# A change to a kernel

A Trainium2 kernel in Tile for eight cores. Each change is traced through the code before it is run; then its result is given, and at the end why.

## The inputs

From the reference program:

~~~python
kernel_name = 'mk_cond_seq_d2_seqx_r4_29cc88'
~~~

The reference program's inputs, by name, type and shape, before any split over the cores:

~~~text
x: bfloat16 [2, 1024, 288]
cond_1152: bfloat16 [2, 288]
L0_cond_P: bfloat16 [288, 64]
L0_cond_W: bfloat16 [2016, 288]
L0_cond_b: bfloat16 [2016]
L1_cond_qkv_w: bfloat16 [288, 864]
L1_cond_qkv_b: bfloat16 [864]
L1_cond_proj_w: bfloat16 [288, 288]
L1_cond_proj_b: bfloat16 [288]
L1_cond_fc1_w: bfloat16 [288, 1152]
L1_cond_fc1_b: bfloat16 [1152]
L1_cond_fc2_w: bfloat16 [1152, 288]
L1_cond_fc2_b: bfloat16 [288]
L1_cond_ada_w: bfloat16 [288, 1728]
L1_cond_ada_b: bfloat16 [1728]
~~~

## The kernel

This version passes the check below. Parts that the changes do not touch are left out, as marked.

~~~python
import numpy as np
from concourse import mybir
import concourse.bass as bass
F32 = mybir.dt.float32
BF = mybir.dt.bfloat16
FH = mybir.dt.float16
FR = mybir.dt.float32r
OP = mybir.AluOpType
AF = mybir.ActivationFunctionType
AX = mybir.AxisListType
NSQ = 3
N_CHOL = 4
N_FAST = 7
N_SWEEP = 10
ADA = (0, 480, 960, 1248)
BIG = 2.0 ** 100
SHIFT = 20.0
SCALE = 18 ** -0.5
LN_SET = "natural_log_exp_and_others"
GELU_SET = "gelu_and_others"
FLIM = 6 * 128 - 0.5
def input_shard_spec():
    return {"x": ("core_a", None, None), "cond_1152": ("core_a", None)}
def _pack(parts, dtype=np.float32):
    off, cols = {}, 0
    for k, v in parts.items():
        off[k] = (cols, v.shape[0], v.shape[1])
        cols += v.shape[1]
    arr = np.zeros((max(v.shape[0] for v in parts.values()), cols), np.float32)
    for k, v in parts.items():
        o, r, w = off[k]
        arr[:r, o:o + w] = v
    return arr, off
# ... lines 34 to 65 left out
def kernel(tc, ins, outs):
    import ml_dtypes
    nc = tc.nc
    V, S, G, T = nc.vector, nc.scalar, nc.gpsimd, nc.tensor
# ... lines 70 to 76 left out
    with tc.sbuf_pool(name="sb", bufs=1) as sp, tc.sbuf_pool(name="wk", bufs=3) as wk, \
            tc.psum_pool(name="pp", bufs=1) as pp, tc.tile_pool(name="dram", bufs=1, space=bass.MemoryType.DRAM) as dp:
        def ps(tag, shape, dt=F32, bufs=1):
            return pp.tile(list(shape), dt, tag=tag, name=tag + "t", bufs=bufs)
        def small(shape, dt=F32):
            return pp.tile(list(shape), dt, tag="s", name="st", bufs=2)
# ... lines 83 to 85 left out
        Pt = sp.tile([96, 3, 64], BF, name="Pt")
        dma(Pt[:], ins["L0_cond_P"][:, :].rearrange("(c p) d -> p c d", p=96))
        ca = sp.tile([64, a_arr.shape[1]], F32, name="ca")
        dma2(ca[:], adram[:, :])
        cc_ = sp.tile([96, 3], BF, name="cc_")
        dma(cc_[:], ins["cond_1152"][0, :].rearrange("(c p) -> p c", p=96))
        cstc = sp.tile([128, c_arr.shape[1]], BF, name="cstc")
        dma2(cstc[:], cdram[:, :])
        cb = sp.tile([128, b_arr.shape[1]], F32, name="cb")
# ... lines 95 to 98 left out
        xA = sp.tile([128, 2, 288], BF, name="xA")
        dma(xA[:], x0.rearrange("(j k p) f -> j p k f", j=4, k=2)[bass.ds(j, 1)].rearrange("o p k f -> (o p) k f"))
        Wt = sp.tile([126, 16, 288], BF, name="Wt")
        wsrc = ins["L0_cond_W"][:, :].rearrange("(p i) f -> p i f", i=16)
        dma(Wt[:, 0:8, :], wsrc[:, 0:8, :])
        aw = sp.tile([96, 3, 1728], BF, name="aw")
# ... lines 105 to 107 left out
        ab = sp.tile([1, 1728], BF, name="ab")
        dma(ab[:], ins["L1_cond_ada_b"][:].unsqueeze(0))
        dma(Wt[:, 8:16, :], wsrc[:, 8:16, :])
        bt = sp.tile([126, 16], BF, name="bt")
        dma(bt[:], ins["L0_cond_b"][:].rearrange("(p i) -> p i", i=16))
        W16 = sp.tile([96, 3, 896], FH, name="W16")
        G.memset(W16[:, :, 864:896], 0.0)
        mIJ = sp.tile([126, 2, 16, 64], FH, name="mIJ")
        dma(mIJ[:].rearrange("p a i n -> p (a i n)"), hdram[:, :])
        qkb = sp.tile([65, 864], BF, name="qkb")
        dma(qkb[64:65, :], ins["L1_cond_qkv_b"][:].unsqueeze(0))
        xB = sp.tile([128, 2, 288], BF, name="xB")
        xbv = x0.rearrange("(h j rh t) f -> j rh h t f", h=16, j=4, rh=2, t=8)
        for rh in range(2):
            dma(xB[:, rh, :], xbv[bass.ds(j, 1), rh].rearrange("o h t f -> (o h) t f"))
        pw = sp.tile([96, 3, 288], BF, name="pw")
        dma(pw[:], ins["L1_cond_proj_w"][:, :].rearrange("(c p) n -> p c n", p=96))
        rows = sp.tile([1, 2, 288], BF, name="rows")
        dma(rows[:, 0, :], ins["L1_cond_proj_b"][:].unsqueeze(0))
        dma(rows[:, 1, :], ins["L1_cond_fc2_b"][:].unsqueeze(0))
        f2 = sp.tile([128, 9, 288], BF, name="f2")
        dma(f2[:], ins["L1_cond_fc2_w"][:, :].rearrange("(m p) n -> p m n", p=128))
        f1 = sp.tile([97, 3, 1152], BF, name="f1")
        dma(f1[0:96], ins["L1_cond_fc1_w"][:, :].rearrange("(c p) n -> p c n", p=96))
        dma(f1[96:97, 2, :], ins["L1_cond_fc1_b"][:].unsqueeze(0))
        def CA(name):
            o, r, w = a_off[name]
            return ca[0:r, o:o + w]
        def CC(name):
            o, r, w = c_off[name]
            return cstc[0:r, o:o + w]
        cbr = sp.tile([128, 132], FR, name="cbr")
        stk, nstk = cbr[:, 0:64], cbr[:, 64:128]
        sel = sp.tile([128, 4], FH, name="sel")
        selb = sp.tile([128, 2, 128], FH, name="selb")
# ... lines 143 to 145 left out
        def const(val, name, shape=(128, 1), dt=F32, eng=V):
            t_ = sp.tile(list(shape), dt, name=name)
            eng.memset(t_[:], val)
            return t_
        car = sp.tile([64, 4, 64], FR, name="car")
        i3r, im3r, identr, negIr = (car[:, k, :] for k in range(4))
        sil = sp.tile([126, 288], F32, name="sil")
        dg = sp.tile([96, 3, 96], FR, name="dg")
        onesb = const(1.0, "onesb", (128, 128), BF)
        onesr = sp.tile([96, 128], FR, name="onesr")
# ... lines 156 to 163 left out
        def tl(shape, dt, name):
            if name not in cache:
                cache[name] = sp.tile(list(shape), dt, name=name)
            return cache[name]
# ... lines 168 to 172 left out
        vd = dp.tile([64, 1152], BF, name="vd")
        Vn = sp.tile([128, 2, 16, 18], BF, name="Vn")
        onesh = const(1.0, "onesh", (65, 1), FH, G)
        Tq = sp.tile([65, 1536], FH, name="Tq")
        G.memset(Tq[:], 0.0)
        W16p = sp.tile([96, 3, 1024], FH, name="W16p")
        V.memset(W16p[:], 0.0)
        d0 = sp.tile([64, 65], F32, name="d0")
        dn = d0[:, 64:65]
        XT = sp.tile([64, 64], F32, name="XT")
        XTb = sp.tile([64, 64], FH, name="XTb")
        PTf = sp.tile([64, 64], F32, name="PTf")
        dcol = sp.tile([64, 1], F32, name="dcol")
        adT = sp.tile([96, 18], F32, name="adT")
        EXT = sp.tile([64, 1153], FH, name="EXT")
        G0 = sp.tile([64, 1153], FH, name="G0")
        RTI = sp.tile([64, 64], F32, name="RTI")
        xAT = sp.tile([96, 3, 256], BF, name="xAT")
        xBT = sp.tile([96, 3, 256], BF, name="xBT")
        xcT = sp.tile([96, 3, 256], FH, name="xcT")
        sumx = sp.tile([128, 320], F32, name="sumx")
        msq = sp.tile([128, 320], F32, name="msq")
        zt = sp.tile([64, 512], FH, name="zt")
        gate = sp.tile([128, 2, 288], F32, name="gate")
        grow = sp.tile([1, 2, 288], BF, name="grow")
        S.copy(car[:].rearrange("p a b -> p (a b)"), ca[:, 0:256])
        def tq3(p0, p1, a):
            return Tq[p0:p1, 512 * a:512 * a + 512].rearrange("p (h d) -> p h d", d=32)[:, :, 0:18]
        for c in range(3):
            G.tensor_copy(W16p[:, c, :].rearrange("p (h d) -> p h d", d=32)[:, :, 0:18], W16[:, c, 0:576].rearrange("p (h d) -> p h d", d=18))
        def chain():
            P2 = sp.tile([96, 3, 64], BF, name="P2")
# ... lines 205 to 219 left out
            St_ = sp.tile([64, 64], FR, name="St_")
            V.tensor_tensor(St_[:], Gn[:], im3, OP.add)
            TX = wk.tile([64, 128], FR, name="TX")
# ... lines 223 to 225 left out
            for it in range(N_CHOL):
                FT = wk.tile([64, 64], FR, name="FT")
                V.tensor_tensor(FT[:], St, mch, OP.mult)
                if it < N_CHOL - 1:
                    if it > 0:
                        Smt = wk.tile([64, 64], FR, name="Sm")
                        V.tensor_copy(Smt[:], St)
                        Sm = Smt[:]
                        TXn = wk.tile([64, 128], FR, name="TX")
                        V.tensor_copy(TXn[:, 64:128], sp2[:, 64:128])
                        TX = TXn
# ... lines 237 to 246 left out
                else:
                    TX = wk.tile([64, 128], FR, name="TX")
# ... lines 249 to 252 left out
            XT0 = sp.tile([64, 64], F32, name="XT0")
# ... lines 254 to 260 left out
            YX = sp.tile([64, 128], F32, name="YX")
# ... lines 262 to 277 left out
            QQ = tl([64, 128], F32, "QQ")
            V.scalar_tensor_tensor(QQ[:, 0:64], q1[:, 0:64], 0.5, CA("mhI"), OP.mult, OP.add)
            V.tensor_scalar(QQ[:, 64:128], q1[:, 64:128], 0.5, None, OP.mult)
            QQr = sp.tile([64, 128], FR, name="QQr")
# ... lines 282 to 286 left out
            for it in range(N_SWEEP + 1):
# ... lines 288 to 291 left out
                mp = wk.tile([64, 1], F32, name="mp")
                junk = wk.tile([64, 64], F32, name="junk")
# ... lines 294 to 296 left out
                uh = wk.tile([64, 1], F32, name="uh")
                V.scalar_tensor_tensor(uh[:], mp[:], -0.5, mp[:], OP.is_ge, OP.add)
                Uo = wk.tile([64, 64], dt_, name="Uo" + "er"[fast])
                V.tensor_tensor(Uo[:], rs[:, 0:64], negM1, OP.mult)
                rec = wk.tile([64, 1], F32, name="rec")
                V.reciprocal(rec[:], uh[:])
                LT = wk.tile([64, 64], dt_, name="LT" + "er"[fast])
# ... lines 304 to 317 left out
        def D(pe=0.0, ops=(), tags="", hold=False, dep=True):
            return pe, [(o[0], float(o[1:])) for o in ops], tags, hold, dep
        zrs, xcfs, done = [], [], set()
        def wait(*names):
            return names
        def th_p():
            yield D(0.3, ["A.2", "A.38"], "M")
            ptp = ps("M", (64, 288), BF)
# ... lines 326 to 333 left out
            pm = sp.tile([96, 64], F32, name="pm")
# ... lines 335 to 341 left out
        Pc = sp.tile([96, 3, 64], F32, name="Pc")
        sc = sp.tile([96, 3, 3], F32, name="sc")
        cTb = sp.tile([96, 3], BF, name="cTb")
        cT = sc[:, 2, :]
        vI = sp.tile([126, 16, 64], FH, name="vI")
        vt = sp.tile([126, 16], F32, name="vt")
        VD = (1, 3, 5, 7, 9, 11, 13, 15)
        VP = (0, 2, 4, 6, 8, 10, 12, 14)
# ... lines 350 to 358 left out
            sib = ps("K", (126, 288))
# ... lines 360 to 362 left out
        def th_dve():
            yield wait("sil")
            for i in VD:
                yield D(0, ["D.37"], dep=False)
                pv = wk.tile([126, 288], BF, name="pv")
                V.scalar_tensor_tensor(pv[:], Wt[:, i, :], 1.0, sil[:], OP.mult, OP.mult, accum_out=vt[:, i:i + 1])
            done.add("vd")
        def th_pool():
            yield wait("sil")
            for i in VP:
                yield D(0, ["G.7", "A.43"], dep=(i == VP[-1]))
                pr = wk.tile([126, 288], F32, name="pr")
                G.tensor_tensor(pr[:], Wt[:, i, :], sil[:], OP.mult)
                pj_ = wk.tile([126, 288], BF, name="pj_")
                S.activation(pj_[:], pr[:], AF.Copy, accum_out=vt[:, i:i + 1])
            done.add("vp")
        def th_e():
            yield wait("vd", "vp")
            yield D(0, ["G.23"])
            G.tensor_copy(cbr[:], cb[:])
# ... lines 383 to 385 left out
            for k in range(2):
                q4 = slice(4 * k, 4 * k + 4)
                yield D(0, ["G.57"], dep=False)
                G.tensor_tensor(vI[:, q4, :], mIJ[:, 0, q4, :], vt[:, q4].unsqueeze(2).broadcast_to([126, 4, 64]), OP.mult)
            yield wait("vi")
            yield D(0.22, [], "E", True, False)
            Aps = ps("E", (128, 64))
# ... lines 393 to 405 left out
            B1 = sp.tile([64, 64], FR, name="B1")
# ... lines 407 to 410 left out
            B2 = sp.tile([64, 64], FR, name="B2")
# ... lines 412 to 416 left out
            B3 = sp.tile([64, 64], FR, name="B3")
            B4 = tl([64, 64], FR, "B4")
            B4s = sp.tile([64, 64], FR, name="B4s")
# ... lines 420 to 422 left out
            pl = sp.tile([64, 4, 64], FR, name="pl")
# ... lines 424 to 434 left out
            eos = sp.tile([64, 128], F32, name="eos")
            S.copy(eos[:], eo[:])
            RR = wk.tile([64, 2, 64], FR, name="RR")
            G.tensor_tensor(RR[:, 0, :], eos[:, 0:64], eos[:, 64:128], OP.add)
            G.tensor_tensor(RR[:, 1, :], eos[:, 0:64], eos[:, 64:128], OP.subtract)
            for k in range(NSQ):
# ... lines 441 to 445 left out
                if k < NSQ - 1:
                    RR = wk.tile([64, 2, 64], FR, name="RR")
# ... lines 448 to 451 left out
        def th_vi():
            yield wait("vt")
            for k in range(4):
                yield D(0, ["A.28"])
                for i in (8 + 2 * k, 9 + 2 * k):
                    S.activation(vI[:, i, :], mIJ[:, 0, i, :], AF.Copy, scale=vt[:, i:i + 1])
            done.add("vi")
        xsq = sp.tile([96, 3, 256], BF, name="xsq")
        def sums(src, dst, tag):
            sm = ps(tag, (128, 320))
            for c in range(3):
                if c:
                    yield D(0.27, ["A.32"] if c == 2 else [], tag, c < 2, c == 2)
                for q in range(4):
                    T.matmul(sm[32 * q:32 * q + 32, 0:64], onesb[0:96, 0:32], src[:, c, 64 * q:64 * q + 64],
                             start=(c == 0), stop=False, skip_group_check=True)
                T.matmul(sm[:, 64:320], onesb[0:96, 0:128], src[:, c, :], start=False, stop=(c == 2), skip_group_check=True)
            S.activation(dst[:], sm[:], AF.Copy, scale=1.0 / 288)
        def th_x():
# ... lines 471 to 481 left out
            xcf = sp.tile([96, 3, 256], F32, name="xcf")
# ... lines 483 to 487 left out
        def th_z():
            yield wait("xat")
            yield D(0.22, [], "Q", True, False)
            zp = ps("Q", (64, 256))
            for c in range(3):
                if c:
                    yield D(0.22, ["A.36"] if c == 2 else [], "Q", c < 2, c == 2)
                T.matmul(zp[:], Pt[:, c, :], xAT[:, c, :], start=(c == 0), stop=(c == 2))
            zr = sp.tile([64, 256], FH, name="zr")
            S.activation(zr[:], zp[:], AF.Copy, scale=dn)
            zrs.append(zr)
            done.add("zr")
        def th_sq():
            yield wait("xc")
            for c in range(3):
                yield D(0, ["A.26"])
                S.activation(xsq[:, c, :], xAT[:, c, :], AF.Square)
            yield D(0.27, [], "K", True, False)
            yield from sums(xsq, msq, "K")
            done.add("sq")
        shc = sp.tile([96, 3], F32, name="shc")
        adr = sp.tile([128, 480], FH, name="adr")
        def th_a():
            yield wait("c")
            yield D(0, ["A.1"])
            S.copy(sel[:], cb[:, 128:132])
            ar = ps("E", (128, 480))
            for c in range(4):
                for hf in range(2):
                    end = c == 3 and hf == 1
                    yield D(0.27, ["A.5"] if end else [], "E", not end, end)
                    for n in range(4):
                        lhs = cTb[:, c:c + 1].broadcast_to([96, 32]) if c < 3 else onesb[0:1, 0:32]
                        c0 = ADA[n] + 240 * hf
                        rhs = aw[:, c, c0:c0 + 240] if c < 3 else ab[:, c0:c0 + 240]
                        T.matmul(ar[32 * n:32 * n + 32, 240 * hf:240 * hf + 240], lhs, rhs, start=(c == 0 and hf == 0), stop=(c == 3),
                                 skip_group_check=True)
            S.copy(adr[:], ar[:])
            done.add("adr")
            yield wait("xc")
            ks = (3, 4, 5, 0, 1, 2, 9, 10, 11, 12, 13, 14)
            for i0 in (0, 4, 8):
                yield D(0.2, ["A1.4"] if i0 == 8 else [], "M", i0 < 8, i0 == 8)
                if i0 == 0:
                    ac_ = ps("M", (96, 18, 2))
                for k in ks[i0:i0 + 4]:
                    n = k // 5 if k < 13 else 3
                    c0 = 96 * k - ADA[n]
                    T.matmul(ac_[:, k, :], adr[:, c0:c0 + 96], sel[:, n:n + 1].broadcast_to([128, 2]),
                             start=True, stop=True, skip_group_check=True)
            one = onesf[0:96]
            S.activation(adT[:, 3:6], ac_[:, 3:6, 0], AF.Identity, bias=one)
# ... lines 540 to 546 left out
            Pcm = sp.tile([96, 3, 65], FH, name="Pcm")
            G.tensor_tensor(Pcm[:, :, 0:64], Pc[:], adT[:, 3:6].unsqueeze(2).broadcast_to([96, 3, 64]), OP.mult)
            G.tensor_copy(Pcm[:, :, 64], adT[:, 0:3])
            for a in range(3):
                yield D(0.22, [], "M", True, False)
                pwp = ps("M", (65, 288))
# ... lines 553 to 562 left out
        def th_g():
            yield wait("xt", "zr")
            yield D(0.21, ["A.26"], "M")
            z2 = ps("M", (64, 256))
            T.matmul(z2[:], XTb[:], zrs[0][:], start=True, stop=True)
            S.copy(zt[:, 0:256], z2[:])
            for o, w in ((1152, 1), (864, 288), (0, 288), (288, 288), (576, 288)):
                if o < 864:
                    yield wait("ext%d" % (o // 288))
                yield D(0.02 + 0.22 * w / 288, ["A.37"], "M")
                xe = ps("M", (64, 288))
                T.matmul(xe[:, 0:w], XTb[:], EXT[:, o:o + w], start=True, stop=True)
                S.copy(G0[:, o:o + w], xe[:, 0:w])
            done.add("g")
        accs = [None] * 3
        def th_acc(a):
            yield wait(*(["xct", "sil", "zr"] + ["sq"] * (a == 1) + ["post"] * (a == 2)))
            if a == 2:
                for c in range(3):
                    for m in range(2):
                        yield D(0.24, [], "EM", True, False)
                        if c == 0 and m == 0:
                            accs[2] = [ps("E", (128, 288)), ps("M", (128, 288))]
                        T.matmul(accs[2][m][:], xcT[:, c, 128 * m:128 * m + 128], W16[:, c, 576:864], start=(c == 0), stop=False)
                return
            for hb in range(4):
                for c in range(3):
                    yield D(0.22, [], "QK"[a], True, False)
                    if hb == 0 and c == 0:
                        accs[a] = ps("QK"[a], (128, 1024))[:]
                    T.matmul(acc(a, hb), heads(W16p[:, c, :], a, hb), xcT[:, c, :], start=(c == 0 and hb % 2 == 0), stop=False, skip_group_check=True)
        def acc(a, hb):
            return accs[a][:, 256 * hb:256 * hb + 256]
        def heads(w, a, hb):
            return w[:, 32 * (16 * a + 4 * hb):32 * (16 * a + 4 * hb) + 128]
        def th_b():
            for rh in range(2):
                yield D(0.32, ["A.5"], "M")
                tp = ps("M", (96, 3, 128))
                for c in range(3):
                    T.matmul(tp[:, c, :], xB[:, rh, 96 * c:96 * c + 96], identb, start=True, stop=True)
                S.copy(xBT[:, :, 128 * rh:128 * rh + 128], tp[:])
            zp = None
            for c in range(3):
                yield D(0.22, ["A.36"] if c == 2 else [], "M", c < 2, c == 2)
                zp = ps("M", (64, 256)) if c == 0 else zp
                T.matmul(zp[:], Pt[:, c, :], xBT[:, c, :], start=(c == 0), stop=(c == 2))
            zr = tl([64, 256], FH, "zrb")
            S.activation(zr[:], zp[:], AF.Copy, scale=dn)
            yield wait("xt")
            yield D(0.21, ["A.26"], "M")
            z2 = ps("M", (64, 256))
            T.matmul(z2[:], XTb[:], zr[:], start=True, stop=True)
            S.copy(zt[:, 256:512], z2[:])
            done.add("b")
        def th_ck():
            yield wait("chain")
            negI, negM1 = CA("negI"), CA("negM1")
            rse, mpe, QQ, FTe_ = cache["rse"], cache["mpe"], cache["QQ"], cache["FTe"]
            rs = rse
            for it in range(3):
                yield D(0, ["D.9" if it < 2 else "D.2"])
                mp = wk.tile([64, 1], F32, name="mp")
                junk = wk.tile([64, 64], F32, name="junk")
# ... lines 627 to 629 left out
                uh = wk.tile([64, 1], F32, name="uh")
                V.scalar_tensor_tensor(uh[:], mp[:], -0.5, mp[:], OP.is_ge, OP.add)
                Uo = wk.tile([64, 64], F32, name="Uoe")
                V.tensor_tensor(Uo[:], rs[:, 0:64], negM1, OP.mult)
                rec = wk.tile([64, 1], F32, name="rec")
                V.reciprocal(rec[:], uh[:])
                LT = wk.tile([64, 64], F32, name="LTe")
# ... lines 637 to 645 left out
        def th_gate():
            yield wait("adr")
            for k, n, c0 in ((0, 1, 576), (1, 3, 1440)):
                yield D(0, ["G.3"])
                G.tensor_copy(selb[:, k, :], cb[:, 128 + n:129 + n].broadcast_to([128, 128]))
                yield D(0.24, ["A.37"], "E")
                gp = ps("E", (128, 288))
                T.matmul(gp[:], selb[:, k, :], adr[:, c0 - ADA[n]:c0 - ADA[n] + 288], start=True, stop=True)
                S.copy(gate[:, k, :], gp[:])
            done.add("gate")
        def th_fold():
            yield wait("gate", "e")
            yield D(0, ["G1.8"])
            G.tensor_tensor(pw[:], pw[:], gate[0:96, 0:1, :].broadcast_to([96, 3, 288]), OP.mult)
            yield D(0, ["G1.2"])
            G.tensor_tensor(grow[:], rows[:], gate[0:1], OP.mult)
            for m in range(0, 9, 3):
                yield D(0, ["G1.8"])
                G.tensor_tensor(f2[:, m:m + 3], f2[:, m:m + 3], gate[:, 1:2, :].broadcast_to([128, 3, 288]), OP.mult)
        import itertools
        sched = tc.manual_schedule(engines={mybir.EngineType.PE, mybir.EngineType.DVE, mybir.EngineType.Activation, mybir.EngineType.Pool})
        sched.__enter__()
        HOP, SLACK = 0.2, 0.1
        free = {"P": 3.0, "D": 3.9, "A": 3.6, "G": 3.0}
        when, held, tagfree = {}, {}, {}
        threads = []
        class Th:
            def __init__(self, name, gen, start):
                self.name, self.gen, self.ready, self.names = name, gen, start, ()
                self.step()
            def step(self):
                self.d = next(self.gen, None)
                while self.d is not None and isinstance(self.d[0], str):
                    self.names, self.d = self.d, next(self.gen, None)
                if self.d is None:
                    threads.remove(self) if self in threads else None
            def plan(self):
                if not all(n in when for n in self.names):
# ... lines 684 to 702 left out
            def run(self, p):
# ... lines 704 to 716 left out
                for n in done - old:
                    when[n] = fin
        def fill(ds, dend, pstart, until=None):
            while until is None or any(th.name in until for th in threads):
                best, low = None, None
                for th in threads:
                    p = th.plan()
                    if p is None or p[0] > pstart:
                        continue
                    if "P" in p[2] and p[2]["P"] > pstart + SLACK:
                        continue
                    if "D" in p[2] and p[2]["D"] > ds + SLACK + 0.25 * (th.name == "e"):
                        continue
                    if th.name in ("k0", "k1", "v"):
                        if low is None or p[0] < low[1][0] - 0.15:
                            low = th, p
                    elif best is None or p[0] < best[1][0] - 0.25:
                        best = th, p
                if low is not None and (best is None or low[1][2]["P"] < best[1][0] - 0.05):
                    best = low
                if best is None:
                    return
                best[0].run(best[1])
        for nm, gen, t0_ in (("s", th_s(), 3.8), ("x", th_x(), 5.6), ("e", th_e(), 11.0), ("vi", th_vi(), 11.0), ("a", th_a(), 8.6), ("p", th_p(), 4.4), ("dv", th_dve(), 7.9),
                             ("po", th_pool(), 7.9), ("z", th_z(), 6.0), ("g", th_g(), 10.0),
                             ("gate", th_gate(), 22.0), ("sq", th_sq(), 20.0), ("k0", th_acc(0), 14.0), ("k1", th_acc(1), 14.0), ("b", th_b(), 24.0),
                             ("fold", th_fold(), 19.0), ("v", th_acc(2), 14.0)):
            threads.append(Th(nm, gen, t0_))
# ... lines 745 to 749 left out
        while True:
            dv, pe, tail = cd
            ds = max(cr, free["D"])
            fill(ds, ds + dv, max(ds + dv + HOP, free["P"]))
            ds = max(cr, free["D"])
            pst = max(ds + dv + HOP, free["P"])
# ... lines 756 to 762 left out
            for n in done - old:
                when[n] = cr + 0.4
            plog.append(round(cr, 2))
        FAR = 1.0e6
        when["chain"] = cr + 0.7
        threads.insert(0, Th("ck", th_ck(), 0.0))
        fill(FAR, FAR, FAR, ("e",))
        print("planned", plog, {n: round(t, 1) for n, t in when.items()}, "left", [th.name for th in threads], free)
        def leftover(name):
            th = ([t_ for t_ in threads if t_.name == name] + [None])[0]
            while th is not None and th.d is not None:
                p = th.plan()
                assert p is not None, name
                th.run(p)
                yield
        RTD = sp.tile([64, 64], FH, name="RTD")
        V.tensor_scalar(RTD[:], RTI[:], dcol[:], None, OP.mult)
        zD = tl([65, 512], FH, "zD")
        V.tensor_scalar(zD[0:64, 0:256], zt[:, 0:256], dcol[:], None, OP.mult)
        for _ in range(6):
            fill(FAR, FAR, free["P"] + 0.1, ("k1", "sq", "g"))
        t0 = small([64, 1])
        T.matmul(t0[:], RTD[:], G0[:, 1152:1153], start=True, stop=True)
        Tm = sp.tile([64, 1], FH, name="Tm")
        V.tensor_copy(Tm[:], t0[:])
        for _ in range(6):
            fill(FAR, FAR, free["P"] + 0.1, ("k1", "sq", "g"))
        mps = small([128, 320])
        for q in range(4):
            T.matmul(mps[32 * q:32 * q + 32, 0:64], Tm[:].broadcast_to([64, 32]), zD[0:64, 64 * q:64 * q + 64],
                     start=True, stop=False, skip_group_check=True)
        T.matmul(mps[:, 64:320], Tm[:].broadcast_to([64, 128]), zD[0:64, 0:256], start=False, stop=True, skip_group_check=True)
        mean = sp.tile([128, 320], F32, name="mean")
        V.scalar_tensor_tensor(mean[:], mps[:], 1.0 / 288, sumx[:], OP.mult, OP.add)
        m2 = sp.tile([128, 320], F32, name="m2")
        V.tensor_tensor(m2[:], mean[:], mean[:], OP.mult)
        fill(FAR, FAR, FAR, ("sq", "g", "a", "ck", "b"))
        for a in range(3):
            t2 = small([64, 288])
            T.matmul(t2[:], RTD[:], G0[:, 288 * a:288 * a + 288], start=True, stop=True)
            S.copy(tq3(0, 64, a), t2[:].rearrange("p (h d) -> p h d", d=18))
        fill(FAR, FAR, FAR, ("k0", "k1", "gate"))
        when["post"] = 0
        sched.__exit__(None, None, None)
        sched = tc.manual_schedule(engines={mybir.EngineType.PE})
        sched.__enter__()
        var = sp.tile([128, 320], F32, name="var")
        V.tensor_tensor(var[:], msq[:], m2[:], OP.subtract)
        V.tensor_scalar(var[:], var[:], 0.0, None, OP.max)
        lnv = sp.tile([128, 320], F32, name="lnv")
        S.activation(lnv[:], var[:], AF.Ln, bias=eps[:])
        S.activation(zD[64:65, 0:256], lnv[64:65, 64:320], AF.Exp, scale=0.5)
        rst2 = sp.tile([128, 2, 64], F32, name="rst2")
        rstq = sp.tile([128, 256], F32, name="rstq")
        S.activation(rstq[:], lnv[:, 64:320], AF.Exp, scale=-1.0, bias=lnsc[:])
        for n_ in ("gate", "fold"):
            for _ in leftover(n_):
                pass
        vacc = leftover("v")
        for _ in vacc:
            pass
        G.tensor_tensor(zD[0:64, 256:512], zt[:, 256:512], dcol[:].broadcast_to([64, 256]), OP.mult)
        Tx = sp.tile([64, 288], FH, name="Tx")
        def correct(a):
            for hb in range(4):
                T.matmul(acc(a, hb), heads(Tq[:], a, hb), zD[:, 0:256], start=False, stop=True, skip_group_check=True)
        qT = sp.tile([128, 2, 8, 16, 4], FH, name="qT")
        kT = sp.tile([128, 2, 8, 16, 4], FH, name="kT")
        vT = sp.tile([128, 2, 8, 16, 4], BF, name="vT")
        qo, ko, vo = [t_[:].rearrange("p r b h t -> p r h b t") for t_ in (qT, kT, vT)]
        def rb(i, rh, n=16):
            return rst2[:, i, 32 * rh:32 * rh + 32].rearrange("p (b t) -> p b t", b=8).unsqueeze(1).broadcast_to([128, n, 8, 4])
        def stds():
            S.activation(vT[:].rearrange("p r b h t -> p (r b) h t"), lnv[:, 0:64].rearrange("p (n t) -> p n t", n=16).unsqueeze(2).broadcast_to([128, 16, 16, 4]),
                         AF.Exp, scale=0.5)
        def evac(a, q, i):
            src = accs[a].rearrange("p (h n) -> p h n", n=256)[32 * i:32 * i + 18, :, 64 * q:64 * q + 64].rearrange("p h (n t) -> p h n t", t=4)
            dst = (qT, kT)[a][32 * q:32 * q + 18].rearrange("p r b (hb i) t -> p i hb (r b) t", i=4)[:, i]
            if a == 0:
                V.tensor_tensor(dst, src, rstq[32 * i:32 * i + 18, 64 * q:64 * q + 64].rearrange("p (n t) -> p n t", t=4).unsqueeze(1).broadcast_to([18, 4, 16, 4]), OP.mult)
            else:
                S.copy(dst, src)
        for m in range(2):
            T.matmul(accs[2][m][:], zD[:, 128 * m:128 * m + 128], tq3(0, 65, 2), start=False, stop=True)
        scol = small([128, 2])
        for m in range(2):
            T.matmul(scol[:, m:m + 1], zD[64:65, 128 * m:128 * m + 128], onesh[64:65, :], start=True, stop=True, skip_group_check=True)
        rcol = sp.tile([128, 2], F32, name="rcol")
        V.reciprocal(rcol[:], scol[:])
        for m in range(2):
            V.tensor_scalar(Vn[:, m], accs[2][m][:].rearrange("p (h d) -> p h d", d=18), rcol[:, m:m + 1], None, OP.mult)
        for m in range(2):
            for t in range(4):
                nc.sync.dma_start(out=vd[:].rearrange("(m n g) (k t d) -> m t (n g) k d", m=2, g=2, t=4, d=18)[m, t],
                                  in_=Vn[:, m].rearrange("(n t) h d -> t n h d", t=4)[t])
        for m in range(2):
            nc.sync.dma_start(out=Vt[:, 2 * m:2 * m + 2, :, :, 0:18].rearrange("p q r s d -> p (q r s) d"),
                              in_=vd[:].flatten().rearrange("(m n e d) -> m e n d", m=2, e=128, d=18)[m])
        correct(0)
        correct(1)
        def blk(t, q, rh, b, n):
            return t[32 * q:32 * q + n, rh, b].rearrange("p h t -> p (h t)")
        Pe = sp.tile([128, 2, 4, 4, 64], BF, name="Pe")
        sc_ = [ps("E", (128, 512))[:], ps("M", (128, 512))[:]]
        def expo(q):
            S.activation(Pe[:, :, q].rearrange("p r s n -> p r (s n)"), sc_[q].rearrange("p (r n) -> p r n", r=2), AF.Exp, bias=shift[:])
        for q in range(4):
            for i in range(4):
                evac(0, q, i)
                evac(1, q, i)
            if q == 2:
                t_ = ps("Q", (128, 1024))
                sc_ += [t_[:, 0:512], t_[:, 512:1024]]
            for g_ in range(2):
                T.matmul(sc_[q][64 * g_:64 * g_ + 64, :], mk[32 * q:32 * q + 5, :], mq[32 * q:32 * q + 5, :].unsqueeze(1).broadcast_to([5, 8, 64]),
                         start=True, stop=False, skip_group_check=True)
            for rh in range(2):
                for s in range(4):
                    for g_ in range(2):
                        o = sc_[q][64 * g_:64 * g_ + 64, 256 * rh + 64 * s:256 * rh + 64 * s + 64]
                        T.matmul(o, blk(kT, q, rh, 2 * s + g_, 18), blk(qT, q, rh, 2 * s + g_, 18), start=False, stop=True, skip_group_check=True)
            if q:
                expo(q - 1)
        expo(3)
        gdm = sp.tile([1, 1], F32, name="gdm")
        S.activation(gdm[:], Pe[0:1, 1, 3, 3, 63:64], AF.Gelu)
        t2 = small([64, 288])
        T.matmul(t2[:], RTD[:], G0[:, 864:1152], start=True, stop=True)
        S.copy(Tx[:], t2[:])
        sched.__exit__(None, None, None)
        On = sp.tile([128, 2, 16, 18], BF, name="On")
        mine = sp.tile([128, 2, 288], BF, name="mine")
        x2 = sp.tile([128, 2, 288], F32, name="x2")
        every = sp.tile([128, 2, 8, 288], BF, name="every")
        def half(rh):
            pj = ps("QK"[rh], (128, 288))
            rden = tl([128, 2, 16], F32, "rden")[:, rh]
            for g_ in range(2):
                pv_ = ps("EM"[g_], (128, 320))
                for q in range(4):
                    for s in range(4):
                        c0 = 20 * (4 * q + s)
                        T.matmul(pv_[64 * g_:64 * g_ + 64, c0:c0 + 19], Pe[64 * g_:64 * g_ + 64, rh, q, s, :], Vt[64 * g_:64 * g_ + 64, q, rh, s, 0:19],
                                 start=True, stop=True, skip_group_check=True)
                ov_ = pv_[64 * g_:64 * g_ + 64, :].rearrange("p (b d) -> p b d", b=16)
                V.reciprocal(rden[64 * g_:64 * g_ + 64, :], ov_[:, :, 18])
                V.tensor_tensor(On[64 * g_:64 * g_ + 64, rh], ov_[:, :, 0:18],
                                rden[64 * g_:64 * g_ + 64, :].unsqueeze(2).broadcast_to([64, 16, 18]), OP.mult)
            yield
            otp = small([96, 384])
            onr = On[:, rh].rearrange("p b d -> p (b d)")
            for c in range(3):
                T.matmul(otp[:, 128 * c:128 * c + 128], onr[:, 96 * c:96 * c + 96], permo, start=True, stop=True)
            OT = tl([96, 384], BF, "OT%d" % rh)
            S.copy(OT[:], otp[:])
            T.matmul(pj[:], zD[0:64, 256 + 128 * rh:256 + 128 * rh + 128], Tx[:], start=True, stop=False)
            T.matmul(pj[:], onesb[0:1, :], grow[:, 0, :], start=False, stop=False)
            for c in range(3):
                T.matmul(pj[:], OT[:, 128 * c:128 * c + 128], pw[:, c, :], start=False, stop=(c == 2))
            V.tensor_tensor(x2[:, rh, :], pj[:], xB[:, rh, :], OP.add)
            yield
            st = tl([128, 6], F32, "st%d" % rh)
            V.bn_stats(st[:], x2[:, rh, :])
            mv = tl([128, 2], F32, "mv%d" % rh)
            V.bn_aggr(mv[:], st[:])
            ls = tl([128, 1], F32, "ls%d" % rh)
            G.tensor_tensor(ls[:], mv[:, 1:2], eps[:], OP.add)
            G.tensor_tensor(ls[:], ls[:], mhalf[:], OP.pow)
            xh = tl([128, 288], BF, "xh%d" % rh)
            V.tensor_scalar(xh[:], x2[:, rh, :], mv[:, 0:1], ls[:], OP.subtract, OP.mult)
            htp = small([96, 384], BF)
            for c in range(3):
                T.transpose(htp[:, 128 * c:128 * c + 128], xh[:, 96 * c:96 * c + 96], identb)
            for c in range(3):
                V.tensor_scalar(xhT[0:96, rh, c, :], htp[:, 128 * c:128 * c + 128], adT[:, 12 + c:13 + c], adT[:, 9 + c:10 + c], OP.mult, OP.add)
            yield
            hT = tl([128, 9, 128], BF, "hT%d" % rh)
            fp = ps("QK"[rh], (128, 1024))
            fq = ps("EM"[rh], (128, 128))
            for m in range(9):
                o = fp[:, 128 * m:128 * m + 128] if m < 8 else fq[:]
                for c in range(3):
                    r = 97 if c == 2 else 96
                    T.matmul(o, f1[0:r, c, 128 * m:128 * m + 128], xhT[0:r, rh, c, :], start=(c == 0), stop=(c == 2))
            for m in range(2):
                S.activation(hT[:, 4 * m:4 * m + 4, :].rearrange("p a b -> p (a b)"), fp[:, 512 * m:512 * m + 512], AF.Gelu)
            S.activation(hT[:, 8, :], fq[:], AF.Gelu)
            yo = small([128, 288])
            T.matmul(yo[:], onesb[0:1, :], grow[:, 1, :], start=True, stop=False)
            for m in range(9):
                T.matmul(yo[:], hT[:, m, :], f2[:, m, :], start=False, stop=(m == 8))
            V.tensor_tensor(mine[:, rh, :], yo[:], x2[:, rh, :], OP.add)
            yield
        def checks():
            mp, mpe, FTe_ = cache['mpl'], cache['mpe'], cache['FTe']
            ck = tl([64, 4], F32, "ck")
            G.tensor_tensor(ck[:, 1:2], mp[:], mpe[:], OP.subtract)
            G.tensor_tensor(ck[:, 1:2], ck[:, 1:2], ck[:, 1:2], OP.mult)
            G.tensor_scalar(good[0:64, 1:2], ck[:, 1:2], 6e-6, None, OP.is_le)
            G.tensor_scalar(ck[:, 2:3], mp[:], -0.5, None, OP.is_ge)
            G.tensor_scalar(ck[:, 2:3], ck[:, 2:3], 0.5, None, OP.subtract)
            G.tensor_tensor(ck[:, 2:3], ck[:, 2:3], dcol[:], OP.mult)
            G.tensor_scalar(good[0:64, 2:3], ck[:, 2:3], 0.0, None, OP.is_ge)
            fe = tl([64, 64], F32, "fe")
            G.tensor_tensor(fe[:], FTe_[:], ident64, OP.subtract)
            junk = wk.tile([64, 64], F32, name="junk")
            V.scalar_tensor_tensor(junk[:], fe[:], 1.0, fe[:], OP.mult, OP.mult, accum_out=ck[:, 0:1])
            G.tensor_scalar(good[0:64, 0:1], ck[:, 0:1], 1e-3, None, OP.is_le)
            junk = wk.tile([64, 64], F32, name="junk")
# ... lines 972 to 974 left out
        def exact_path():
# ... lines 976 to 980 left out
            M = tl([64, 128], F32, "Mel")
# ... lines 982 to 1000 left out
            def pivots():
                V.scalar_tensor_tensor(jk[:], M[:, 0:64], 1.0, ident64, OP.mult, OP.mult, accum_out=co[:, 0:1])
            X1, X2, X2T, Yx = (tl([64, 64], F32, n_) for n_ in ("X1el", "X2el", "X2T", "Yel"))
            def mm(dst, lhsT, rhs):
                o = small([64, 128])
                T.matmul(o[:, 0:64], lhsT, rhs, start=True, stop=True)
                S.copy(dst, o[:, 0:64])
            for n_ in range(2):
                if n_ == 0:
                    G.tensor_copy(M[:, 0:64], Gn[:])
                else:
                    mm(X2T[:], X1[:], ident64)
                    mm(Yx[:], Gn[:], X2T[:])
# ... lines 1014 to 1017 left out
                G.tensor_tensor(co[:, 1:2], co[:, 0:1], mhalf[0:64], OP.pow)
                V.tensor_scalar((X1, X2)[n_][:], M[:, 64:128], co[:, 1:2], None, OP.mult)
            mm(X2T[:], X2[:], ident64)
            mm(XT[:], X1[:], X2T[:])
# ... lines 1022 to 1024 left out
            pivots()
            V.tensor_scalar(dcol[:], co[:, 0:1], 0.0, 2.0, OP.is_ge, OP.mult)
            V.tensor_scalar(dcol[:], dcol[:], -1.0, None, OP.add)
            nsq = 12
            Uf = tl([128, 64], F32, "Uf")
# ... lines 1030 to 1032 left out
            T.matmul(bp[:], Uf[:], cb[:, 64:128], start=False, stop=True)
            C1, C2, C3, C4 = (tl([64, 64], F32, "Cx%d" % n_) for n_ in range(4))
            S.copy(C1[:], bp[:])
            mm(C2[:], C1[:], C1[:])
# ... lines 1037 to 1050 left out
            RF = tl([64, 2, 64], F32, "RF")
            V.tensor_tensor(RF[:, 0, :], pf[:, 2, :], pf[:, 3, :], OP.add)
            V.tensor_tensor(RF[:, 1, :], pf[:, 2, :], pf[:, 3, :], OP.subtract)
            for k in range(nsq):
                sq = small([64, 2, 64])
                T.matmul(sq[:, 0, :], RF[:, 1, :], RF[:, 0, :], start=True, stop=True)
                T.matmul(sq[:, 1, :], RF[:, 0, :], RF[:, 1, :], start=True, stop=True)
                S.copy(RF[:], sq[:])
            V.tensor_tensor(RTI[:], RF[:, 1, :], ident64, OP.subtract)
            for zr_, o in ((zrs[0], 0), (cache["zrb"], 256)):
                z2 = small([64, 256])
                T.matmul(z2[:], XTb[:], zr_[:], start=True, stop=True)
                S.copy(zt[:, o:o + 256], z2[:])
            for o, w in ((0, 288), (288, 288), (576, 288), (864, 288), (1152, 1)):
                xe = small([64, 288])
                T.matmul(xe[:, 0:w], XTb[:], EXT[:, o:o + w], start=True, stop=True)
                S.copy(G0[:, o:o + w], xe[:, 0:w])
            V.tensor_scalar(RTD[:], RTI[:], dcol[:], None, OP.mult)
            G.tensor_tensor(zD[0:64, :], zt[:], dcol[:].broadcast_to([64, 512]), OP.mult)
            t0 = small([64, 1])
            T.matmul(t0[:], RTD[:], G0[:, 1152:1153], start=True, stop=True)
            V.tensor_copy(Tm[:], t0[:])
            for a in range(4):
                t2 = small([64, 288])
                T.matmul(t2[:], RTD[:], G0[:, 288 * a:288 * a + 288], start=True, stop=True)
                if a < 3:
                    S.copy(tq3(0, 64, a), t2[:].rearrange("p (h d) -> p h d", d=18))
                else:
                    S.copy(Tx[:], t2[:])
            mps = small([128, 320])
            for q in range(4):
                T.matmul(mps[32 * q:32 * q + 32, 0:64], Tm[:].broadcast_to([64, 32]), zD[0:64, 64 * q:64 * q + 64],
                         start=True, stop=False, skip_group_check=True)
            T.matmul(mps[:, 64:320], Tm[:].broadcast_to([64, 128]), zD[0:64, 0:256], start=False, stop=True, skip_group_check=True)
            V.scalar_tensor_tensor(mean[:], mps[:], 1.0 / 288, sumx[:], OP.mult, OP.add)
            G.tensor_tensor(m2[:], mean[:], mean[:], OP.mult)
            G.tensor_tensor(var[:], msq[:], m2[:], OP.subtract)
            V.tensor_scalar(var[:], var[:], 0.0, None, OP.max)
            S.activation(lnv[:], var[:], AF.Ln, bias=eps[:])
            S.activation(zD[64:65, 0:256], lnv[64:65, 64:320], AF.Exp, scale=0.5)
            S.activation(rst2[:, 0, :], lnv[:, 0:64], AF.Exp, scale=-1.0, bias=lnsc[:])
            S.activation(rst2[:, 1, :], lnv[:, 0:64], AF.Exp, scale=-0.5)
            for a in range(3):
                dst, sc1 = (qT, kT, vT)[a], (0, None, 1)[a]
                qf = tl([128, 16, 64], F32, "qf")
                with tc.For_i(0, 16, 1) as h:
                    d = small([128, 64])
                    o = bass.ds(h * 18 + 288 * a, 32)
                    wh, th_ = tl([96, 3, 32], FH, "whx"), tl([65, 32], FH, "thx")
                    G.tensor_copy(wh[:], W16[:, :, o])
                    G.tensor_copy(th_[:], Tq[:, bass.ds(h * 32 + 512 * a, 32)])
                    for q in range(4):
                        for c in range(3):
                            T.matmul(d[32 * q:32 * q + 32, :], wh[:, c, :], xcT[:, c, 64 * q:64 * q + 64],
                                     start=(c == 0), stop=False, skip_group_check=True)
                        T.matmul(d[32 * q:32 * q + 32, :], th_[:], zD[:, 64 * q:64 * q + 64],
                                 start=False, stop=True, skip_group_check=True)
                    S.copy(qf[:, bass.ds(h, 1), :].rearrange("p o n -> p (o n)"), d[:])
                if a == 2:
                    stds()
                for rh in range(2):
                    src = qf[:].rearrange("p h (r b t) -> p r h b t", r=2, b=8)[:, rh]
                    to = (qo, ko, vo)[a][:, rh]
                    if a == 0:
                        V.tensor_tensor(to, src, rb(0, rh), OP.mult)
                    elif a == 1:
                        S.copy(to, src)
                    else:
                        for q in range(4):
                            S.copy(to[32 * q:32 * q + 18], src[32 * q:32 * q + 18])
            Sf = tl([128, 4, 512], F32, "Sf")
            mx = tl([128, 4, 8], F32, "mxs")
            for q in range(4):
                bank = small([128, 512])
                for g_ in range(2):
                    T.matmul(bank[64 * g_:64 * g_ + 64, :], mq[32 * q:32 * q + 5, :], mk[32 * q:32 * q + 5, :].unsqueeze(1).broadcast_to([5, 8, 64]),
                             start=True, stop=False, skip_group_check=True)
                for rh in range(2):
                    for s in range(4):
                        for g_ in range(2):
                            o = bank[64 * g_:64 * g_ + 64, 256 * rh + 64 * s:256 * rh + 64 * s + 64]
                            T.matmul(o, blk(qT, q, rh, 2 * s + g_, 18), blk(kT, q, rh, 2 * s + g_, 18), start=False, stop=True, skip_group_check=True)
                V.tensor_reduce(mx[:, q, :], bank[:].rearrange("p (b n) -> p b n", b=8), AX.X, OP.max)
                V.tensor_tensor(Sf[:, q, :].rearrange("p (b n) -> p b n", b=8), bank[:].rearrange("p (b n) -> p b n", b=8),
                                mx[:, q, :].unsqueeze(2).broadcast_to([128, 8, 64]), OP.subtract)
            Pn = tl([128, 4, 512], BF, "Pn")
            S.activation(Pn[:].rearrange("p q n -> p (q n)"), Sf[:].rearrange("p q n -> p (q n)"), AF.Exp)
            S.activation(gdm[:], Pn[0:1, 0, 0:1], AF.Gelu)
            for q in range(4):
                for rh in range(2):
                    pt_ = small([128, 256])
                    for s in range(4):
                        for g_ in range(2):
                            p0 = 64 * g_
                            T.matmul(pt_[p0:p0 + 64, 64 * s:64 * s + 64], Pn[p0:p0 + 64, q, 256 * rh + 64 * s:256 * rh + 64 * s + 64],
                                     identb[p0:p0 + 64, p0:p0 + 64], start=True, stop=True, skip_group_check=True)
                    S.copy(Pe[:, rh, q].rearrange("p s n -> p (s n)"), pt_[:])
                vp = ps("EM"[q % 2], (128, 160), BF)
                for rh in range(2):
                    for s in range(4):
                        for g_ in range(2):
                            b = 4 * rh + s
                            T.transpose(vp[64 * g_:64 * g_ + 64, 20 * b:20 * b + 19], blk(vT, q, rh, 2 * s + g_, 19),
                                        identb[32 * q:32 * q + 19, 32 * q:32 * q + 19])
                S.copy(Vt[:, q, :, :, 0:19], vp[:].rearrange("p (r s d) -> p r s d", r=2, s=4)[:, :, :, 0:19])
            for h_ in (half(0), half(1)):
                next(h_)
                next(h_)
        hs = half(0), half(1)
        next(hs[0])
        next(hs[1])
        gd = tl([128, 2, 32], F32, "gd")
# ... lines 1163 to 1172 left out
        flag = sp.tile([1, 1], mybir.dt.int32, name="flag")
# ... lines 1174 to 1181 left out
        for h_ in hs:
            for _ in h_:
                pass
        with tc.collective(replica_groups=[list(range(8))], shared_outs=[every[:]], sems=2) as cc:
            for rh in range(2):
# ... lines 1187 to 1191 left out
        for rh in range(2):
            for b in range(2):
                (nc.sync if b else nc.scalar).dma_start(ov[b, rh], every[64 * b:64 * b + 64, rh].rearrange("p t f -> p (t f)"))
~~~

## The check

Each version is built for the chip and then run in the instruction-level simulator with its race detector on. The run must end, and the outputs must be finite and agree with the reference within bounds. A version can fail by a data race, a semaphore race, a deadlock, NaN or inf, wrong values, a read of memory that it has not written, or a refusal by the build. The simulator fills memory that was never written with NaN and refuses most reads of bytes that still belong to an earlier tile. Tile gives a tile its slot at its first write; tiles of one tag take their slots in the order in which the code first writes them, while other ready work may be reordered; a deadlock over slots is found when the kernel is built.

## Change 1, to the kernel above

~~~diff
--- before.py
+++ after.py
@@ -596,6 +596,7 @@
         def heads(w, a, hb):
             return w[:, 32 * (16 * a + 4 * hb):32 * (16 * a + 4 * hb) + 128]
         def th_b():
+            yield wait("late")
             for rh in range(2):
                 yield D(0.32, ["A.5"], "M")
                 tp = ps("M", (96, 3, 128))
@@ -796,7 +797,7 @@
         V.scalar_tensor_tensor(mean[:], mps[:], 1.0 / 288, sumx[:], OP.mult, OP.add)
         m2 = sp.tile([128, 320], F32, name="m2")
         V.tensor_tensor(m2[:], mean[:], mean[:], OP.mult)
-        fill(FAR, FAR, FAR, ("sq", "g", "a", "ck", "b"))
+        fill(FAR, FAR, FAR, ("sq", "g", "a", "ck"))
         for a in range(3):
             t2 = small([64, 288])
             T.matmul(t2[:], RTD[:], G0[:, 288 * a:288 * a + 288], start=True, stop=True)
@@ -821,25 +822,27 @@
         vacc = leftover("v")
         for _ in vacc:
             pass
-        G.tensor_tensor(zD[0:64, 256:512], zt[:, 256:512], dcol[:].broadcast_to([64, 256]), OP.mult)
         Tx = sp.tile([64, 288], FH, name="Tx")
         def correct(a):
             for hb in range(4):
                 T.matmul(acc(a, hb), heads(Tq[:], a, hb), zD[:, 0:256], start=False, stop=True, skip_group_check=True)
-        qT = sp.tile([128, 2, 8, 16, 4], FH, name="qT")
-        kT = sp.tile([128, 2, 8, 16, 4], FH, name="kT")
+        qT = sp.tile([128, 16, 2, 8, 4], FH, name="qT")
+        kT = sp.tile([128, 16, 2, 8, 4], FH, name="kT")
+        qS = sp.tile([128, 4, 256], FH, name="qS")
         vT = sp.tile([128, 2, 8, 16, 4], BF, name="vT")
-        qo, ko, vo = [t_[:].rearrange("p r b h t -> p r h b t") for t_ in (qT, kT, vT)]
+        qo, ko = [t_[:].rearrange("p h r b t -> p r h b t") for t_ in (qT, kT)]
+        vo = vT[:].rearrange("p r b h t -> p r h b t")
         def rb(i, rh, n=16):
             return rst2[:, i, 32 * rh:32 * rh + 32].rearrange("p (b t) -> p b t", b=8).unsqueeze(1).broadcast_to([128, n, 8, 4])
         def stds():
             S.activation(vT[:].rearrange("p r b h t -> p (r b) h t"), lnv[:, 0:64].rearrange("p (n t) -> p n t", n=16).unsqueeze(2).broadcast_to([128, 16, 16, 4]),
                          AF.Exp, scale=0.5)
         def evac(a, q, i):
-            src = accs[a].rearrange("p (h n) -> p h n", n=256)[32 * i:32 * i + 18, :, 64 * q:64 * q + 64].rearrange("p h (n t) -> p h n t", t=4)
-            dst = (qT, kT)[a][32 * q:32 * q + 18].rearrange("p r b (hb i) t -> p i hb (r b) t", i=4)[:, i]
+            src = accs[a].rearrange("p (h n) -> p h n", n=256) if a else qS[:]
+            src = src[32 * i:32 * i + 18, :, 64 * q:64 * q + 64]
+            dst = (qT, kT)[a][32 * q:32 * q + 18].rearrange("p (hb i) r b t -> p i hb (r b t)", i=4)[:, i]
             if a == 0:
-                V.tensor_tensor(dst, src, rstq[32 * i:32 * i + 18, 64 * q:64 * q + 64].rearrange("p (n t) -> p n t", t=4).unsqueeze(1).broadcast_to([18, 4, 16, 4]), OP.mult)
+                (G if i in (9,) else V).tensor_copy(dst, src)
             else:
                 S.copy(dst, src)
         for m in range(2):
@@ -859,9 +862,14 @@
             nc.sync.dma_start(out=Vt[:, 2 * m:2 * m + 2, :, :, 0:18].rearrange("p q r s d -> p (q r s) d"),
                               in_=vd[:].flatten().rearrange("(m n e d) -> m e n d", m=2, e=128, d=18)[m])
         correct(0)
+        for n_ in range(2):
+            V.tensor_tensor(qS[:, 2 * n_:2 * n_ + 2], accs[0].rearrange("p (h n) -> p h n", n=256)[:, 2 * n_:2 * n_ + 2],
+                            rstq[:].unsqueeze(1).broadcast_to([128, 2, 256]), OP.mult)
         correct(1)
         def blk(t, q, rh, b, n):
-            return t[32 * q:32 * q + n, rh, b].rearrange("p h t -> p (h t)")
+            return t[32 * q:32 * q + n, :, rh, b]
+        def vblk(q, rh, b):
+            return vT[32 * q:32 * q + 19, rh, b].rearrange("p h t -> p (h t)")
         Pe = sp.tile([128, 2, 4, 4, 64], BF, name="Pe")
         sc_ = [ps("E", (128, 512))[:], ps("M", (128, 512))[:]]
         def expo(q):
@@ -883,6 +891,11 @@
                         T.matmul(o, blk(kT, q, rh, 2 * s + g_, 18), blk(qT, q, rh, 2 * s + g_, 18), start=False, stop=True, skip_group_check=True)
             if q:
                 expo(q - 1)
+            if q == 1:
+                when["late"] = 0
+                for _ in leftover("b"):
+                    pass
+                G.tensor_tensor(zD[0:64, 256:512], zt[:, 256:512], dcol[:].broadcast_to([64, 256]), OP.mult)
         expo(3)
         gdm = sp.tile([1, 1], F32, name="gdm")
         S.activation(gdm[:], Pe[0:1, 1, 3, 3, 63:64], AF.Gelu)
@@ -1150,7 +1163,7 @@
                     for s in range(4):
                         for g_ in range(2):
                             b = 4 * rh + s
-                            T.transpose(vp[64 * g_:64 * g_ + 64, 20 * b:20 * b + 19], blk(vT, q, rh, 2 * s + g_, 19),
+                            T.transpose(vp[64 * g_:64 * g_ + 64, 20 * b:20 * b + 19], vblk(q, rh, 2 * s + g_),
                                         identb[32 * q:32 * q + 19, 32 * q:32 * q + 19])
                 S.copy(Vt[:, q, :, :, 0:19], vp[:].rearrange("p (r s d) -> p r s d", r=2, s=4)[:, :, :, 0:19])
             for h_ in (half(0), half(1)):
~~~

### Trace

1. The hunks in order.
 - `th_b` gains `yield wait("late")`.
 - The pre-sweep `fill` drops `"b"`.
 - The Pool product into `zD[0:64, 256:512]` is removed from its early place. `qT`, `kT` become `[128, 16, 2, 8, 4]`; `qS [128, 4, 256]` FH is new (2048 B per partition); `qo`, `ko` are re-derived. `evac(0)` becomes a copy out of `qS`.
 - After `correct(0)`, two VectorE products fill `qS` from `accs[0]` (tag Q).
 - `blk` becomes a strided view; `vblk` is new.
 - At `q == 1` the loop sets `when["late"]`, drains thread b (tag M, `xBT`, `zrb`, `zt[:, 256:512]`) and then forms `zD[0:64, 256:512]`.
 - The exact path's transpose uses `vblk`.

2. `wait("late")` and the fills. Could b run early, or block a fill? `plan` starts with `if not all(n in when for n in self.names)`, and nothing printed adds "late" before `when["late"] = 0`. A fill loops `while until is None or any(th.name in until ...)`; the names left are sq, g, a, ck, and later k0, k1, gate. Their printed waits (`c`, `xc`, `xt`, `zr`, `ext0` to `ext2`, `chain`, `adr`, `xct`, `sil`, `sq`) do not include "b". So those fills end without b.

3. Who reads what b makes? `xBT` is read only by b's `zp` matmuls. `zt[:, 256:512]` is read by the moved Pool product and by `exact_path`. `cache["zrb"]` is read in `exact_path`. All of these are written after the drain in code order. `zD[0:64, 256:512]` is read by `half` and rewritten by `exact_path`, both later. `correct` and the `mps` matmuls take columns 0:256, and the V matmuls take 0:128 and 128:256. No read now precedes its writer.

4. `leftover("b")` asserts that `p is not None`. Names needed: "late", now set, then "xt", which th_g also waits for and which a finished fill of g implies. Thread v ends with every step `D(0.24, [], "EM", True, False)`, so a hold on M may remain in `held`. Whether `plan` refuses b for that lies in left-out lines and is not guessed at.

5. PSUM slot M, one buffer. At q=1 `sc_[1]` receives its mask and score matmuls, then `expo(0)` is written, then b's `tp = ps("M", (96, 3, 128))`. `expo(1)`, the last reader of `sc_[1]`, is written only in trip q=2, after b. Is this a slot deadlock? PE is in the manual schedule, so PE holds at tp's first matmul until `sc_[1]` is released. The release needs the q=1 matmuls, already earlier on PE, and `expo(1)` on ScalarE. The second schedule names only `mybir.EngineType.PE`, so ScalarE work may be reordered. `expo(1)` needs only `sc_[1]`, `shift` and its own part of `Pe`; it needs no q=2 PE work. The copy of tp into `xBT` is not ready while tp is unwritten, so it cannot be placed ahead and block. `expo(1)` runs, M frees, tp proceeds: no cycle.

6. The rest of the M chain: tp for rh=0 (1536 B, one bank) is freed by its `S.copy`; then tp for rh=1, zp (freed by the `zr` activation), and z2 (freed by the copy into `zt`). None of those readers depends on later PE work. Next M user is `pv_` in `half`, later. Trip q=2 opens tag Q for `t_`; the holder is `accs[0]`, whose last readers are now the two `qS` products written after `correct(0)`, so no later evac is needed. K still waits on `evac(1, 3, i)`, which depends on `correct(1)`, ahead of the score loop on PE.

7. The `qS` products. For n_=0: source `accs[0]` blocks 0:2, 512 fp32, exactly one bank; n_=1: blocks 2:4, the next bank. Shape `[128, 2, 256]` against `rstq[:].unsqueeze(1).broadcast_to([128, 2, 256])`. One PSUM input and one SBUF input: the Trainium skill's PSUM page allows VectorE at most one tensor input from PSUM, so this is legal. Are rows 32i+18..32i+31 defined? `heads` supplies 128 stationary columns; `W16p` and `Tq` are memset to 0 in the gaps, so those rows hold zeros. `rstq` is written over all 128 partitions. The product is rounded once to FH, as the former direct write to `qT` was; the copy FH to FH adds no rounding.

8. `evac(0, q, i)`. First trip q=0, i=0: source `qS[0:18, :, 0:64]`, `[18, 4, 64]`; destination `qT[0:18]` rearranged `p (hb i) r b t -> p i hb (r b t)`, `[:, 0]`, also `[18, 4, 64]`. r, b, t have strides 32, 4, 1, so they merge. Middle trip q=2, i=1: partitions 32:50, columns 128:192, into partitions 64:82, heads 1, 5, 9, 13. Last q=3, i=3: partitions 96:114, columns 192:256, heads 3, 7, 11, 15. The head is 4·hb+i, matching `heads`; the old order `(r b) t` is the same token order. `i in (9,)` is never true, so VectorE does every q copy. It has one input, so it cannot be the instruction with two SBUF inputs in different quadrants that begins the quadrant hang. For a=1 ScalarE copies `accs[1]` into the same shape.

9. `blk(kT, q, rh, b, 18)` is `[18, 16, 4]`: head stride 64, t contiguous, 64 columns as stationary; the moving operand is likewise 64 columns, output `[64, 64]`. Column order is h then t, identical to the former merged `(h t)`. Is a two-dimensional free pattern acceptable? The Trainium skill describes an operand as a start address with step and count pairs in a 4-D layout, which fits for both operands. The moving mask operand `[5, 8, 64]` into a flat bank shows the shape difference itself is handled. Start partitions 32q are unchanged, so row groups and banks are unchanged.

10. Exact path. `qo`, `ko` give `p r h b t`; `[:, rh]` is `[128, 16, 8, 4]`, equal to the `rb` broadcast and to the `qf` view. `vT` keeps its old layout, and `vblk` gives 19 rows by a contiguous `(h t)` of 64, what the old `blk` gave. No other printed use of `blk(vT` remains.

11. The moved Pool product touches SBUF only: `zt`, `dcol`, `zD`. `dcol` comes from the chain, and `exact_path` rewrites it later under tracked order. Tile orders the product after `S.copy(zt[:, 256:512], z2[:])` and before the `pj` matmuls.

12. Weighing: the riskiest new access is tp taking slot M while `sc_[1]` still awaits `expo(1)`; the schedule `engines={mybir.EngineType.PE}`, with `expo(1)` dependent only on earlier PE work, closes it. The remaining doubt is the unseen `held` test in `plan`, which could trip the assert. No printed line gives a fault; the forecast is a pass.

Verdict before the run: it passes the check (chance of passing: 75 in 100).

### Result

The version was refused by the build.

~~~text
AssertionError: matmul: the stationary operand (lhsT) lowers to [[1024, 18], [64, 16], [1, 4]], which must be a [K, M] pattern with exactly one free dimension (got 3 dims including the partition dim); slice or rearrange lhsT so its free dims merge (the compiler back end: "RHS AP can only have one free dimension")
~~~

## Trying a fix

The message is about a stationary operand of `[[1024, 18], [64, 16], [1, 4]]`: 18 rows, 16 heads at step 64, 4 tokens at step 1. In the new layout `[128, 16, 2, 8, 4]` one head spans 2*8*4 = 64 elements, so `blk(kT, ...)` leaves h and t unmergeable; step 9 accepted this. The moving operand may keep two free dimensions. A repair must give the stationary side an (h t) that merges into one free dimension. Restoring only `kT` cures the main loop and keeps the new `qT` and `qS`. `exact_path` has the same slip with `blk(qT, ...)` stationary; there q goes into `kT` and k into `qT`. Separately, thread v's last step holds "M", and a left-out `held` test would likely refuse b in `leftover("b")`; v is finished, so its entry is dropped.

~~~diff
--- before.py
+++ after.py
@@ -828,9 +828,9 @@
                 T.matmul(acc(a, hb), heads(Tq[:], a, hb), zD[:, 0:256], start=False, stop=True, skip_group_check=True)
         qT = sp.tile([128, 16, 2, 8, 4], FH, name="qT")
-        kT = sp.tile([128, 16, 2, 8, 4], FH, name="kT")
+        kT = sp.tile([128, 2, 8, 16, 4], FH, name="kT")
         qS = sp.tile([128, 4, 256], FH, name="qS")
         vT = sp.tile([128, 2, 8, 16, 4], BF, name="vT")
-        qo, ko = [t_[:].rearrange("p h r b t -> p r h b t") for t_ in (qT, kT)]
-        vo = vT[:].rearrange("p r b h t -> p r h b t")
+        qo = qT[:].rearrange("p h r b t -> p r h b t")
+        ko, vo = [t_[:].rearrange("p r b h t -> p r h b t") for t_ in (kT, vT)]
         def rb(i, rh, n=16):
             return rst2[:, i, 32 * rh:32 * rh + 32].rearrange("p (b t) -> p b t", b=8).unsqueeze(1).broadcast_to([128, n, 8, 4])
@@ -841,9 +841,10 @@
             src = accs[a].rearrange("p (h n) -> p h n", n=256) if a else qS[:]
             src = src[32 * i:32 * i + 18, :, 64 * q:64 * q + 64]
-            dst = (qT, kT)[a][32 * q:32 * q + 18].rearrange("p (hb i) r b t -> p i hb (r b t)", i=4)[:, i]
             if a == 0:
+                dst = qT[32 * q:32 * q + 18].rearrange("p (hb i) r b t -> p i hb (r b t)", i=4)[:, i]
                 (G if i in (9,) else V).tensor_copy(dst, src)
             else:
-                S.copy(dst, src)
+                dst = kT[32 * q:32 * q + 18].rearrange("p r b (hb i) t -> p i hb (r b) t", i=4)[:, i]
+                S.copy(dst, src.rearrange("p h (n t) -> p h n t", t=4))
         for m in range(2):
             T.matmul(accs[2][m][:], zD[:, 128 * m:128 * m + 128], tq3(0, 65, 2), start=False, stop=True)
@@ -868,5 +869,7 @@
         correct(1)
         def blk(t, q, rh, b, n):
-            return t[32 * q:32 * q + n, :, rh, b]
+            return t[32 * q:32 * q + n, rh, b].rearrange("p h t -> p (h t)")
+        def qblk(q, rh, b):
+            return qT[32 * q:32 * q + 18, :, rh, b]
         def vblk(q, rh, b):
             return vT[32 * q:32 * q + 19, rh, b].rearrange("p h t -> p (h t)")
@@ -889,9 +892,10 @@
                     for g_ in range(2):
                         o = sc_[q][64 * g_:64 * g_ + 64, 256 * rh + 64 * s:256 * rh + 64 * s + 64]
-                        T.matmul(o, blk(kT, q, rh, 2 * s + g_, 18), blk(qT, q, rh, 2 * s + g_, 18), start=False, stop=True, skip_group_check=True)
+                        T.matmul(o, blk(kT, q, rh, 2 * s + g_, 18), qblk(q, rh, 2 * s + g_), start=False, stop=True, skip_group_check=True)
             if q:
                 expo(q - 1)
             if q == 1:
                 when["late"] = 0
+                held.pop("M", None)
                 for _ in leftover("b"):
                     pass
@@ -1124,5 +1128,5 @@
                 for rh in range(2):
                     src = qf[:].rearrange("p h (r b t) -> p r h b t", r=2, b=8)[:, rh]
-                    to = (qo, ko, vo)[a][:, rh]
+                    to = (ko, qo, vo)[a][:, rh]
                     if a == 0:
                         V.tensor_tensor(to, src, rb(0, rh), OP.mult)
@@ -1143,5 +1147,5 @@
                         for g_ in range(2):
                             o = bank[64 * g_:64 * g_ + 64, 256 * rh + 64 * s:256 * rh + 64 * s + 64]
-                            T.matmul(o, blk(qT, q, rh, 2 * s + g_, 18), blk(kT, q, rh, 2 * s + g_, 18), start=False, stop=True, skip_group_check=True)
+                            T.matmul(o, blk(kT, q, rh, 2 * s + g_, 18), qblk(q, rh, 2 * s + g_), start=False, stop=True, skip_group_check=True)
                 V.tensor_reduce(mx[:, q, :], bank[:].rearrange("p (b n) -> p b n", b=8), AX.X, OP.max)
                 V.tensor_tensor(Sf[:, q, :].rearrange("p (b n) -> p b n", b=8), bank[:].rearrange("p (b n) -> p b n", b=8),
~~~

Both score products now have a stationary operand of 64 contiguous columns in h, t order, and `exact_path` still forms q against k because both its writes and its reads swap tiles. No new tile is added. The doubts are the moving `[18, 16, 4]` against a `[64, 64]` output, where `[5, 8, 64]` gives a precedent, and faults hidden until now: the drain of thread b under tag M and the 2048 bytes of `qS`. A pass is more likely than not. Chance of passing: 77 in 100.

The patched version passed the check.

The run confirms that the patched version builds and agrees with the reference; it was not run on a chip. The patch cures the fault and keeps `qS`, the strided `qT` and the late b. It gives up the new layout of `kT` only, and it mends the exact path by swapping the tiles. Nothing printed shows whether the run entered the exact path, so the values that this swap gives rest on the reading of the code. `held.pop("M", None)` rests on a guess at left-out lines; no run tested b without it, so its need is not proven.

## Why change 1 failed

The deciding rule is in the message: the stationary operand must be a `[K, M]` pattern with exactly one free dimension, so its head step would have to be 4, the length of the token run. Before the change, `rearrange("p h t -> p (h t)")` on `[128, 2, 8, 16, 4]` met it with one run of 64 for both tiles, so either could stand first in the matmul. The message names no line; likely it is the first score matmul at `q == 0`.

On a chip. The build refuses this version, so no program exists and nothing reaches a chip.

The trace in hindsight. Step 9 went wrong. It asked "Is a two-dimensional free pattern acceptable?" and answered "which fits for both operands", taking a general 4-D operand encoding as the limit for each matmul operand. Its support, the mask operand `[5, 8, 64]`, is a moving operand and shows nothing about the stationary one. The step had written out `[18, 16, 4]` with head stride 64, so the two free dimensions were seen.

Step 10 followed `vblk` and the `qo`, `ko` writes but not the exact path's `blk(qT, ...)` as lhsT, a second place with the same fault. Step 12's "No printed line gives a fault" does not hold: the new `blk` and the score matmul that takes it as lhsT are both printed.

Step 4 left a possible assertion from `held` open. The patched version drops the entry for "M" before `leftover("b")`; whether b would have failed without that was not run, since the score matmul at `q == 0` comes first.

To carry over. When a tile read as a matmul's stationary operand changes its dimension order, write out the steps and counts of the slice and check that its free dimensions merge into one. A strided moving operand does not show that the stationary side accepts the same pattern.
